# A change to a kernel

A Trainium2 kernel in raw Bass for eight cores. Each change is traced through the code before it is run; then its result is given, and at the end why.

## The inputs

From the reference program:

~~~python
kernel_name = 'mk_seq_postln_d1_jaxref_4096_76ff36'
def setup_inputs(seed: int = 0):
    np.random.seed(seed)
    _w = jnp.asarray
    def _L0_attn_setup():
        import jax, jax.numpy as jnp
        import numpy as np
        HIDDEN = 4096
        N_HEADS = 32
        N_KV_HEADS = 8
        HEAD_DIM = HIDDEN // N_HEADS
        N_REP = N_HEADS // N_KV_HEADS
        KV_DIM = N_KV_HEADS * HEAD_DIM
        def _kaiming_uniform(key, out_f, in_f):
            bound = 1.0 / np.sqrt(in_f)
            return jax.random.uniform(key, (out_f, in_f), jnp.float32, -bound, bound)
        def bitnet_linear(x, weight, scale_param):
            s = jnp.maximum(jnp.mean(jnp.abs(weight), axis=1), 1e-08)
            binary_w = jnp.sign(weight / s[:, None])
            y = jnp.einsum('bsi,oi->bso', x, binary_w)
            y = y * (s * scale_param)[None, None, :]
            return jnp.nan_to_num(y, nan=0.0, posinf=1000000.0, neginf=-1000000.0)
        key = jax.random.key(seed)
        ks = jax.random.split(key, 5)
        return {'hidden_states': jax.random.normal(ks[0], (1, 2048, HIDDEN), jnp.float32), 'q_weight': _kaiming_uniform(ks[1], HIDDEN, HIDDEN), 'q_scale': jnp.ones((HIDDEN,), jnp.float32), 'k_weight': _kaiming_uniform(ks[2], KV_DIM, HIDDEN), 'k_scale': jnp.ones((KV_DIM,), jnp.float32), 'v_weight': _kaiming_uniform(ks[3], KV_DIM, HIDDEN), 'v_scale': jnp.ones((KV_DIM,), jnp.float32), 'o_weight': _kaiming_uniform(ks[4], HIDDEN, HIDDEN), 'o_scale': jnp.ones((HIDDEN,), jnp.float32)}
    _L0_attn_in = _L0_attn_setup()
    def _L0_ffn_setup():
        import jax, jax.numpy as jnp
        import numpy as np
        B, S, D_IN, D_OUT = (2, 2048, 4096, 4096)
        E, K, R = (8, 2, 16)
        SCALING = 32.0 / 16.0
        key = jax.random.key(seed)
        ks = jax.random.split(key, 6)
        x = jax.random.normal(ks[0], (B, S, D_IN), dtype=jnp.float32)
        gate_w = jax.random.normal(ks[1], (E, D_IN), dtype=jnp.float32) * 0.02
        base_w = jax.random.normal(ks[2], (D_OUT, D_IN), dtype=jnp.float32) * 0.02
        base_b = jax.random.normal(ks[3], (D_OUT,), dtype=jnp.float32) * 0.02
        lora_A = jax.random.normal(ks[4], (E, R, D_IN), dtype=jnp.float32) * 0.02
        lora_B = jax.random.normal(ks[5], (E, D_OUT, R), dtype=jnp.float32) * 0.02
        return {'x': x, 'gate_w': gate_w, 'base_w': base_w, 'base_b': base_b, 'lora_A': lora_A, 'lora_B': lora_B}
    _L0_ffn_in = _L0_ffn_setup()
    _d = {
        "L0_attn_hidden_states": _L0_attn_in["hidden_states"],
        "L0_attn_q_weight": _L0_attn_in["q_weight"],
        "L0_attn_q_scale": _L0_attn_in["q_scale"],
        "L0_attn_k_weight": _L0_attn_in["k_weight"],
        "L0_attn_k_scale": _L0_attn_in["k_scale"],
        "L0_attn_v_weight": _L0_attn_in["v_weight"],
        "L0_attn_v_scale": _L0_attn_in["v_scale"],
        "L0_attn_o_weight": _L0_attn_in["o_weight"],
        "L0_attn_o_scale": _L0_attn_in["o_scale"],
        "L0_ffn_gate_w": _L0_ffn_in["gate_w"],
        "L0_ffn_base_w": _L0_ffn_in["base_w"],
        "L0_ffn_base_b": _L0_ffn_in["base_b"],
        "L0_ffn_lora_A": _L0_ffn_in["lora_A"],
        "L0_ffn_lora_B": _L0_ffn_in["lora_B"],
    }
    _x0 = _d["L0_attn_hidden_states"]
    _d["L0_attn_hidden_states"] = jax.random.normal(jax.random.fold_in(jax.random.key(seed), 1), (4, 4096, 4096), dtype=_x0.dtype)
    del _x0
    return _d
~~~

## The kernel

This version passes the check below. Parts that the changes do not touch are left out, as marked.

~~~python
import numpy as np
import ml_dtypes
from contextlib import ExitStack
import concourse.bass as bass
import concourse.mybir as mybir
from concourse.bass_utils import run_bass_kernel_spmd
F32 = mybir.dt.float32
BF16 = mybir.dt.bfloat16
AF = mybir.ActivationFunctionType
ALU = mybir.AluOpType
AX = mybir.AxisListType
BF = ml_dtypes.bfloat16
D = 4096
S = 4096
T = 2048
H = 32
HK = 8
HD = 128
NQT = 4
NP = 16
NG = 8
RSQ = float(1.0 / np.sqrt(HD))
NQF = float(-0.5 * np.sqrt(HD))
NKF = float(-0.5 / np.sqrt(HD))
GROUPS = [4, 5, 6, 7, 1, 2, 3, 0]
class Ctx:
    pass
def sem(c, name):
    return c.st.enter_context(c.nc.semaphore(name))
def sems(c, name, n):
    return [sem(c, f"{name}{j}") for j in range(n)]
def dma_no(n, ring):
    return 16 * (n // ring + 1)
def declare(c):
    nc, st = c.nc, c.st
    def inp(name, shape, dt=F32):
        return nc.dram_tensor(name, shape, dt, kind="ExternalInput")
    def scr(name, shape, dt=BF16):
        return nc.dram_tensor(name, shape, dt, kind="Internal")
# ... lines 40 to 52 left out
    c.y = nc.dram_tensor("y", [NQT, 32, 128, 512], F32, kind="ExternalOutput")
# ... lines 54 to 63 left out
    c.A = st.enter_context(nc.sbuf_tensor("A", [128, 106400], BF16))
    a = c.A.ap()
    af = a.bitcast(F32)
    def b16(off, n):
        return a[:, off // 2:off // 2 + n]
    def f32(off, n):
        return af[:, off // 4:off // 4 + n]
# ... lines 71 to 101 left out
    c.PS = st.enter_context(nc.psum_tensor("PS", [128, 4096], F32))
    ps = c.PS.ap()
    c.bank = [ps[:, 512 * j:512 * j + 512] for j in range(8)]
    c.ps = ps
class KV:
    W_EACH = 20
# ... lines 108 to 147 left out
    def pieces(self, gi):
        a = 64 + self.W_EACH * (gi - 1)
        all_ = list(range(a, min(a + self.W_EACH, 64 + 136))) if gi else []
        return all_[:5], all_[5:13], all_[13:]
    def tiles(self, gi):
        return [t for t in range(5 * (gi - 1), min(5 * gi, 32))] if gi else []
    def misc(self, gi, what, j=0):
        order = {0: ["sk"] + [("n", a) for a in range(8)] + ["sv"]}
        n = 0
        for g in range(NG):
            seq = order.get(g) or ((["sq"] if g >= 2 else []) + [("n", a) for a in range(8)])
            if g == gi:
                return n + seq.index((what, j) if what == "n" else what)
            n += len(seq)
        return n
    def square(self, kc):
        return self.wqb[kc - 4][:, 0:512] if kc in (4, 5) else self.ksq[kc % 4]
def kv_sp(c, kv, sy):
# ... lines 166 to 168 left out
    def load_x(gi, dc):
        n = gi * 32 + dc
        if n >= 3:
            sy.wait_ge(kv.xc, n - 2)
        sy.dma_start(kv.xst[n % 3], c.x.ap()[GROUPS[gi], dc, :, :]).then_inc(kv.xl[n % 3], 16)
# ... lines 174 to 196 left out
    for gi in range(NG):
# ... lines 198 to 200 left out
        for dp in range(16):
            if gi + 1 < NG:
                load_x(gi + 1, 2 * dp)
                load_x(gi + 1, 2 * dp + 1)
            if dp % 2 and dp // 2 < len(t):
                load_w(t[dp // 2])
def kv_act(c, kv, s):
    def cast_x(gi, dc):
        n = gi * 32 + dc
        s.wait_ge(kv.xl[n % 3], dma_no(n, 3))
        if gi >= 1:
            if dc // 2 < 15:
                s.wait_ge(kv.xf, 15 * (gi - 1) + dc // 2 + 1)
            else:
                s.wait_ge(kv.out, 16 * gi)
            if dc == 0 and GROUPS[gi - 1] in (1, 2, 3):
                s.wait_ge(kv.xs, 64 * GROUPS[gi - 1])
        s.activation(c.XG[:, dc, :], kv.xst[n % 3], AF.Copy).then_inc(kv.xc, 1)
# ... lines 219 to 239 left out
    def square_k(gi, ko):
        kc = 8 * gi + ko
        s.wait_ge(kv.kd, kc + 1)
        if kc >= 6:
            g4, k4 = (kc - 4) // 8, (kc - 4) % 8
            s.wait_ge(kv.mm, kv.misc(g4, "n", k4) + 1)
        s.activation(kv.square(kc), kv.kev[kc % 3], AF.Square).then_inc(kv.ka, 1)
    def evac_v(gi, vi):
        n = 16 * gi + 8 + vi
        s.wait_ge(kv.out, n + 1)
        pv = 2 * gi + vi // 4
        if pv:
            s.wait_ge(kv.vs, 16 * pv)
        hf, ts = vi % 2, (vi // 2) % 2
        s.activation(kv.vev[:, 4 * hf:4 * hf + 4, ts, :],
                     c.bank[n % 6].rearrange("p (a b) -> p a b", a=4), AF.Copy).then_inc(kv.va, 1)
    s.wait_ge(kv.cst, 80)
    s.activation(c.gtb, kv.gtf, AF.Copy).then_inc(kv.gtc, 1)
# ... lines 258 to 278 left out
    for gi in range(1, NG):
# ... lines 280 to 284 left out
        for k in range(4, 12):
            if k - 4 < len(b):
                take_w(b[k - 4])
            if k < 8:
# ... lines 289 to 291 left out
        for dp in range(16):
            if gi + 1 < NG:
                cast_x(gi + 1, 2 * dp)
                cast_x(gi + 1, 2 * dp + 1)
            if dp % 2 and dp // 2 < len(t):
                take_w(t[dp // 2])
        evac_v(gi, 5)
        evac_v(gi, 7)
def kv_pe(c, kv, t):
    def bank_free(n):
        m = n - 6
        if m < 0:
            return
        gi, k = m // 16, m % 16
        if k < 8:
            t.wait_ge(kv.kd, 8 * gi + k + 1)
        elif k % 2 == 0:
            t.wait_ge(kv.vd, 4 * gi + (k - 8) // 2 + 1)
        else:
            t.wait_ge(kv.va, 4 * gi + (k - 8) // 2 + 1)
    def mm(gi, k, dc):
        b = c.bank[(16 * gi + k) % 6]
        if k < 8:
            return t.matmul(b, kv.WK[:, dc, k * 128:k * 128 + 128], c.XG[:, dc, :],
                            start=(dc == 0), stop=(dc == 31))
        ts, hf = (k - 8) // 2, k % 2
        return t.matmul(b, c.XG[:, dc, ts * 128:ts * 128 + 128],
                        kv.WV[:, dc, hf * 512:hf * 512 + 512], start=(dc == 0), stop=(dc == 31))
    def misc_bank(m):
        if m >= 2:
            t.wait_ge(kv.mr, m - 1)
        return c.bank[6 + m % 2]
    def norm(gi, ko):
        kc = 8 * gi + ko
        t.wait_ge(kv.ka, kc + 1)
        b = misc_bank(kv.misc(gi, "n", ko))
        t.matmul(b, c.onesb, kv.square(kc), start=True, stop=True).then_inc(kv.mm, 1)
    def scale_kv(acc, m):
        b = misc_bank(m)
        for k in range(8):
            last = t.matmul(b[:, k:k + 1], acc[:, k * 128:k * 128 + 128], c.onesf[:, 0:1],
                            start=True, stop=True)
        last.then_inc(kv.mm, 1)
    def scale_q(gi, m):
        b = misc_bank(m)
        ts = kv.tiles(gi)
        t.wait_ge(kv.aq, ts[-1] + 1)
        for j, tl in enumerate(ts):
            last = t.matmul(b[:, j:j + 1], kv.absq[tl % 8], c.onesf[:, 0:1], start=True, stop=True)
        last.then_inc(kv.mm, 1)
# ... lines 342 to 367 left out
    def scale_v():
        t.wait_ge(kv.wabs, 64)
        scale_kv(kv.accv, kv.misc(0, "sv"))
# ... lines 371 to 380 left out
                scale_q(gi - 1, kv.misc(gi, "sq"))
            norm(gi, k - 4)
        by_dc(gi, [12, 13, 14, 15], free_x=True)
    scale_q(NG - 1, kv.misc(NG, ""))
def kv_dve(c, kv, v):
    parts = [0]
    steps = [0]
    def step(i):
        steps[0] += 1
        i.then_inc(kv.scl, 1)
    def sums(n):
        v.wait_ge(kv.wl[n % 3], dma_no(n, 3))
        src = kv.wst[n % 3].rearrange("p (o j) -> p o j", j=2)
        acc = (kv.acck if n < 32 else kv.accv)[:, (n % 2) * 512:(n % 2) * 512 + 512]
        if n % 32 < 2:
            v.tensor_reduce(acc, src, AX.X, ALU.add,
                            apply_absolute_value=True).then_inc(kv.wabs, 1)
            return
        v.wait_ge(kv.wabs, n)
        parts[0] += 1
        v.tensor_reduce(kv.tmp, src, AX.X, ALU.add, apply_absolute_value=True).then_inc(kv.tab, 1)
        v.wait_ge(kv.tab, parts[0])
        v.tensor_tensor(acc, acc, kv.tmp, ALU.add).then_inc(kv.wabs, 1)
    def piece(n):
        m = n - 64
        if m >= 128:
            return
        tl, q = m // 4, m % 4
        if q == 0:
            v.wait_ge(kv.wabs, n)
            if tl:
                v.wait_ge(kv.aq, tl)
        v.wait_ge(kv.wl[n % 3], dma_no(n, 3))
        v.tensor_reduce(kv.absp[:, :, q], kv.wst[n % 3].rearrange("p (d o j) -> p o d j", d=4, j=2),
                        AX.XY, ALU.add, apply_absolute_value=True).then_inc(kv.wabs, 1)
        if q == 3:
            v.wait_ge(kv.wabs, n + 1)
            if tl >= 8:
                v.wait_ge(kv.mm, kv.misc((tl - 8) // 5 + 2, "sq") + 1)
            v.tensor_reduce(kv.absq[tl % 8], kv.absp, AX.X, ALU.add).then_inc(kv.aq, 1)
    def evac_k(gi, ko):
        n, kc = 16 * gi + ko, 8 * gi + ko
        v.wait_ge(kv.out, n + 1)
        if kc >= 3:
            v.wait_ge(kv.ks[kc % 3], dma_no(kc - 3, 3))
            v.wait_ge(kv.ka, kc - 2)
        v.tensor_scalar(kv.kev[kc % 3], c.bank[n % 6], c.sk[:, ko:ko + 1], None,
                        ALU.mult).then_inc(kv.kd, 1)
    def evac_v(gi, vi):
        n = 16 * gi + 8 + vi
        v.wait_ge(kv.out, n + 1)
        pv = 2 * gi + vi // 4
        if pv:
            v.wait_ge(kv.vs, 16 * pv)
        v.tensor_copy(kv.vev[:, 0:4, (vi // 2) % 2, :],
                      c.bank[n % 6].rearrange("p (a b) -> p a b", a=4)).then_inc(kv.vd, 1)
    def norm_max(gi, ko):
        m = kv.misc(gi, "n", ko)
        v.wait_ge(kv.mm, m + 1)
        v.tensor_reduce(c.KM[:, ko * 8 + gi:ko * 8 + gi + 1], c.bank[6 + m % 2], AX.X,
                        ALU.max).then_inc(kv.mr, 1)
    def scale_kv(m, col, out):
        v.wait_ge(kv.mm, m + 1)
        v.tensor_scalar(c.tmp8, c.bank[6 + m % 2][:, 0:8], 1.0 / 4096.0, 1e-8, ALU.mult,
                        ALU.max).then_inc(kv.mr, 1)
        v.wait_ge(kv.mr, m + 1)
        step(v.tensor_tensor(out, c.tmp8, col, ALU.mult))
        v.wait_ge(kv.scl, steps[0])
    def scale_q(gi, m):
        ts = kv.tiles(gi)
        n = len(ts)
        v.wait_ge(kv.mm, m + 1)
        v.tensor_scalar(c.tmp8[:, 0:n], c.bank[6 + m % 2][:, 0:n], 1.0 / 4096.0, 1e-8, ALU.mult,
                        ALU.max).then_inc(kv.mr, 1)
        v.wait_ge(kv.mr, m + 1)
        step(v.scalar_tensor_tensor(c.sq[:, ts[0]:ts[0] + n], c.tmp8[:, 0:n], RSQ,
                                    c.qsc[:, ts[0]:ts[0] + n], ALU.mult, ALU.mult))
        v.wait_ge(kv.scl, steps[0])
    v.wait_ge(kv.cst, 80)
    v.wait_ge(kv.gtc, 1)
    for n in range(32):
        sums(n)
    scale_kv(kv.misc(0, "sk"), c.ksc, c.sk)
    for ko in range(6):
        evac_k(0, ko)
    sums(32)
    sums(33)
    for d2 in range(1, 16):
        sums(32 + 2 * d2)
        sums(33 + 2 * d2)
        if d2 >= 6 and d2 % 2 == 0:
            norm_max(0, d2 // 2 - 3)
    norm_max(0, 5)
    evac_k(0, 6)
    evac_k(0, 7)
    evac_v(0, 0)
    evac_v(0, 2)
    norm_max(0, 6)
    norm_max(0, 7)
    scale_kv(kv.misc(0, "sv"), c.vsc, c.sv)
    evac_v(0, 4)
    evac_v(0, 6)
    for gi in range(1, NG):
        a, b, t = kv.pieces(gi)
        for n in a:
            piece(n)
        for ko in range(4):
            evac_k(gi, ko)
        for k in range(4, 12):
            if k - 4 < len(b):
                piece(b[k - 4])
            if k < 8:
                evac_k(gi, k)
            elif k % 2 == 0:
                evac_v(gi, k - 8)
            if k == 4 and gi >= 2:
                scale_q(gi - 1, kv.misc(gi, "sq"))
            norm_max(gi, k - 4)
        for n in t:
            piece(n)
        evac_v(gi, 4)
        evac_v(gi, 6)
    scale_q(NG - 1, kv.misc(NG, ""))
    v.wait_ge(kv.mr, kv.misc(NG, "") + 1)
    v.tensor_reduce(c.tmp8, c.KM.rearrange("p (a b) -> p a b", a=8), AX.X,
                    ALU.max).then_inc(kv.nk, 1)
    v.wait_ge(kv.nk, 1)
    v.tensor_scalar(c.nk, c.tmp8, NKF, None, ALU.mult).then_inc(kv.nk, 1)
def kv_pool(c, kv, g):
    def store_w(n):
        m = n - 64
        g.wait_ge(kv.ws, n + 1)
        src = kv.wqb[m % 2]
        if m < 128:
            dst = c.WQS.ap()[m // 4, :, (m % 4) * 1024:(m % 4) * 1024 + 1024]
        elif m < 132:
            dst = c.LAS.ap()[:, (m - 128) * 1024:(m - 128) * 1024 + 1024]
        else:
            dst = c.LBS.ap()[:, (m - 132) * 1024:(m - 132) * 1024 + 1024]
        g.dma_start(dst, src).then_inc(kv.wst_done[m % 2], 16)
    def store_k(gi, ko):
        kc, gr = 8 * gi + ko, GROUPS[gi]
        g.wait_ge(kv.kd, kc + 1)
        g.dma_start(c.KS.ap()[ko, gr // 2, :, (gr % 2) * 512:(gr % 2) * 512 + 512],
                    kv.kev[kc % 3]).then_inc(kv.ks[kc % 3], 16)
    def store_v(gi, half):
        gr = GROUPS[gi]
        g.wait_ge(kv.vd, 4 * gi + 2 * half + 2)
        g.wait_ge(kv.va, 4 * gi + 2 * half + 2)
        c8 = (gr % 2) * 4 + half * 2
        g.dma_start(c.VS.ap()[:, gr // 2, :, c8 * 128:c8 * 128 + 256].rearrange("h p d -> p h d"),
                    kv.vev.rearrange("p h t d -> p h (t d)")).then_inc(kv.vs, 16)
    def store_x(gi):
        for j in range(4):
            g.wait_ge(kv.xc, 32 * gi + 8 * j + 8)
            g.dma_start(c.XB.ap()[GROUPS[gi] - 1, :, j * 4096:j * 4096 + 4096],
                        c.XG[:, 8 * j:8 * j + 8, :].rearrange("p a b -> p (a b)")
                        ).then_inc(kv.xs, 16)
    for ko in range(8):
        store_k(0, ko)
    store_v(0, 0)
    store_v(0, 1)
    for gi in range(1, NG):
        a, b, t = kv.pieces(gi)
        if GROUPS[gi] in (1, 2, 3):
            store_x(gi)
        for n in a:
            store_w(n)
        for ko in range(4):
            store_k(gi, ko)
        for k in range(4, 12):
            if k - 4 < len(b):
                store_w(b[k - 4])
            if k < 8:
                store_k(gi, k)
        store_v(gi, 0)
        for n in t:
            store_w(n)
        store_v(gi, 1)
    for kc in range(61, 64):
        g.wait_ge(kv.ks[kc % 3], dma_no(kc, 3))
    g.wait_ge(kv.vs, 16 * 2 * NG)
    for m in (134, 135):
        g.wait_ge(kv.wst_done[m % 2], dma_no(m, 2))
    g.wait_ge(kv.xs, 64 * 3)
class Fill:
    def __init__(self, kind, qt, x, n):
        self.kind, self.qt, self.x, self.n = kind, qt, x, n
class Plan:
    LEN = {"Q": 32, "N": 1, "D": 2, "SO": 1, "O": 32, "S1": 1, "S2": 1, "G": 32, "L": 32, "T": 4,
           "F": 33}
    TAKEN = {"Q": "qa", "N": "nr", "D": "dl", "SO": "so", "O": "rt", "F": "rt", "S1": "s1",
             "G": "gl", "L": "lw", "T": "lo"}
    def __init__(self):
        self.fills = []
        self.toks = []
        self.later = []
        self.now = 0
        self.n_ln = 0
        self.bank, self.before, self.recent = [], [], [None, None]
        self.open = None
        self.order()
        self.weights()
        self.count()
    def fill(self, kind, qt, x):
        f = len(self.fills)
        self.fills.append(Fill(kind, qt, x, self.LEN[kind]))
        bank = 1 - self.bank[f - 1 if self.open is None else self.open] if f else 0
        self.bank.append(bank)
        self.before.append(self.recent[bank])
        self.recent[bank] = f
        return f
    def mm(self, f, a, b):
        self.toks.append(("M", f, a, b))
        if b < self.fills[f].n:
            self.open = f
            return
        if self.open == f:
            self.open = None
        kind = self.fills[f].kind
        if kind in ("O", "F"):
            self.due(2, ("SQ", f))
            self.due(4, ("AC", f))
        elif kind == "D":
            self.due(2, ("AO", self.fills[f].x))
        elif kind == "G":
            self.due(1, ("GE", f))
            self.due(2, ("GX", f))
    def whole(self, kind, qt, x):
        f = self.fill(kind, qt, x)
        self.mm(f, 0, self.fills[f].n)
    def due(self, steps, tok):
        self.later.append((self.now + steps, tok))
    def step(self, n=1):
        for _ in range(n):
            self.now += 1
            ready = [x for x in self.later if x[0] <= self.now]
            self.later = [x for x in self.later if x[0] > self.now]
            for _, tok in ready:
                self.toks.append(tok)
    def ln(self, which, qt, do):
        self.toks.append(("LN", self.n_ln, which, qt, do))
        if which == 0:
            self.due(1, ("XB", self.n_ln, qt, do))
        self.n_ln += 1
    def side(self, q, u):
        fills, stats, rows = [], [], []
        if q == 0:
            return fills, stats, rows
        a = 15 if q == 1 else 13
        b = 19
        p = q - 1
        if u < a:
            for do in range(32 * u // a, 32 * (u + 1) // a):
                if q == 1:
                    fills.append(("SO", p, do))
                fills.append(("O", p, do))
        if u >= b:
            if u == b:
                fills += [("G", p, 0), ("L", p, 0)]
            n = 32 - b
            for do in range(32 * (u - b) // n, 32 * (u - b + 1) // n):
                fills.append(("F", p, do))
        if u == a or (u == 0 and q >= 2):
            k = (p, 0) if u else (p - 1, 1)
            stats = [("S1", *k), ("S2", *k)]
        if a <= u < b:
            at = [32 * (j - 10) // (16 * (b - a) - 10) for j in range(16 * (u - a), 16 * (u - a) + 17)]
            rows = [(0, p, range(max(at[j], 0), max(at[j + 1], 0))) for j in range(16)]
        elif q >= 2 and 1 <= u < a:
            at = [32 * j // (16 * (a - 1)) for j in range(16 * (u - 1), 16 * (u - 1) + 17)]
            rows = [(1, p - 1, range(at[j], at[j + 1])) for j in range(16)]
        return fills, stats, rows
    def order(self):
        self.whole("Q", 0, 0)
        self.whole("N", 0, 0)
        self.toks.append(("S", 0))
        last = 32 * NQT
        for i in range(last):
            q, u = i // 32, i % 32
            fills, stats, rows = self.side(q, u)
            todo = [(k, a, b) for k, a, b in fills]
            first, end = 0, 16
            if i + 1 < last:
                at = 0
                if u == 31:
                    at = len(todo) // 2
                todo.insert(at, ("Q", (i + 1) // 32, i + 1))
            total = sum(self.LEN[k] for k, _, _ in todo)
            if total <= 40:
                first, end = (5, 13) if u == 31 else (0, 13)
            done, at, cur, pos = 0, 0, None, 0
            n_step = None
            for p in range(NP):
                g = 16 * i + p
                if g + 1 < 16 * last:
                    self.toks.append(("S", g + 1))
                if i and p == 3:
                    self.whole("D", (i - 1) // 32, i - 1)
                if n_step == p:
                    self.whole("N", (i + 1) // 32, i + 1)
                if stats and p == 6:
                    for kind, qt, x in stats:
                        self.whole(kind, qt, x)
                quota = total if p >= end - 1 else max(0, total * (p - first + 1) // (end - first))
                while done < quota:
                    if cur is None:
                        kind, qt, x = todo[at]
                        at += 1
                        cur, pos = self.fill(kind, qt, x), 0
                    n = min(self.fills[cur].n - pos, quota - done)
                    self.mm(cur, pos, pos + n)
                    pos += n
                    done += n
                    if pos == self.fills[cur].n:
                        if self.fills[cur].kind == "Q":
                            n_step = min(p + 2, 15)
                        elif self.fills[cur].kind == "G":
                            self.due(4, ("T+", self.fills[cur].qt))
                        cur = None
                self.toks.append(("V", g))
                if rows:
                    which, qt, dos = rows[p]
                    for do in dos:
                        self.ln(which, qt, do)
                self.step()
                self.gate_turn()
        self.tail()
    def gate_turn(self):
        for j in range(len(self.toks) - 1, -1, -1):
            if self.toks[j][0] == "T+":
                qt = self.toks.pop(j)[1]
                self.whole("T", qt, 0)
                return
            if self.toks[j][0] in ("S", "M"):
                return
    def unit(self, kind, qt, x):
        f = self.fill(kind, qt, x)
        n = self.fills[f].n
        for a in range(0, n, 8):
            b = n if a + 16 > n else a + 8
            self.mm(f, a, b)
            self.step()
            if b == n:
                return
    def tail(self):
        self.step(3)
        self.whole("D", 3, 127)
        self.step(6)
        for do in range(32):
            if do == 1:
                self.whole("S1", 2, 1)
                self.whole("S2", 2, 1)
            if do >= 4:
                for j in range(32 * (do - 4) // 28, 32 * (do - 3) // 28):
                    self.ln(1, 2, j)
            self.unit("O", 3, do)
        self.step(6)
        self.whole("S1", 3, 0)
        self.whole("S2", 3, 0)
        for do in range(32):
            self.ln(0, 3, do)
            self.step()
        self.step(2)
        self.whole("G", 3, 0)
        self.unit("L", 3, 0)
        self.step(6)
        self.whole("T", 3, 0)
        for do in range(32):
            self.unit("F", 3, do)
        self.step(6)
        self.whole("S1", 3, 1)
        self.whole("S2", 3, 1)
        for do in range(32):
            self.ln(1, 3, do)
            self.step()
    def weights(self):
        self.wt = []
        self.wno = {}
        for f, x in enumerate(self.fills):
            if x.kind in ("Q", "O", "F", "L"):
                self.wno[f] = len(self.wt)
                self.wt.append(f)
        self.made = [self.fills[f].kind in ("O", "F") and self.fills[f].qt == 0 for f in self.wt]
        toks = []
        for tok in self.toks:
            toks.append(tok)
            if tok[0] == "M" and tok[1] in self.wno:
                nxt = self.wno[tok[1]] + 2
                n = self.fills[tok[1]].n
                if nxt < len(self.wt) and self.made[nxt]:
                    for j in range(-(-4 * tok[2] // n), -(-4 * tok[3] // n)):
                        toks.append(("WP", nxt, j))
        self.toks = toks
    def count(self):
        self.comp, self.taken, self.unitno = {}, {}, {}
        self.at = {}
        n = dict.fromkeys(["qa", "nr", "dl", "so", "rt", "s1", "s2", "gl", "lw", "lo"], 0)
        self.find = {}
        for j, tok in enumerate(self.toks):
            if tok[0] == "M":
                x = self.fills[tok[1]]
                if tok[3] < x.n:
                    continue
                f = tok[1]
                self.comp[f] = len(self.comp) + 1
                self.at["M", f] = j
                self.find[x.kind, x.qt, x.x] = f
                if x.kind == "S2":
                    n["s2"] += 1
                    self.taken[f] = ("st", 3 * n["s2"] - 1)
                else:
                    s = self.TAKEN[x.kind]
                    n[s] += 1
                    self.taken[f] = (s, n[s])
                    if x.kind in ("O", "F"):
                        self.unitno[f] = n[s] - 1
            elif tok[0] in ("S", "V", "LN"):
                self.at[tok[0], tok[1]] = j
            elif tok[0] == "WP":
                self.at["WP", tok[1], tok[2]] = j
        self.units = sorted(self.unitno, key=lambda f: self.unitno[f])
        self.lnno = {(t[2], t[3], t[4]): t[1] for t in self.toks if t[0] == "LN"}
        self.loads, self.stores, self.pieces = [0], [0], []
        self.loadno, self.storeno, self.pieceno = {}, {}, {}
        nl, ns, npc, nlo = [0] * 3, [0] * 3, 0, 0
        self.nsums = {}
        self.lorano = {}
        no = 0
        for w in range(len(self.wt)):
            s = w % 3
            if self.made[w]:
                self.pieceno[w] = npc
                npc += 4
                ns[s] += 1
                if self.fills[self.wt[w]].kind == "O":
                    self.nsums[w] = no
                    no += 4
                else:
                    self.lorano[w] = nlo
                    nlo += 1
            else:
                nl[s] += 1
            self.loadno[w], self.storeno[w] = nl[s], ns[s]
    def done(self, kind, qt, x):
        return self.comp[self.find[kind, qt, x]]
    def stat_no(self, which, qt):
        return (self.taken[self.find["S2", qt, which]][1] + 1) // 3
    def stats_before(self, u):
        x = self.fills[self.units[u - 1]]
        return self.done("S2", x.qt, "OF".index(x.kind))
    def bf16_before(self, n):
        return sum(1 for (which, _, _), m in self.lnno.items() if which == 0 and m < n)
class Tok:
    def __init__(self, c):
        w, r = c.WR, c.RS
        self.K = c.b16(w, 4096)
        self.V = c.b16(w + 8192, 4096)
        self.W = [c.b16(w + 16384 + 8448 * j, 4224).rearrange("p (a b) -> p a b", a=33)
                  for j in range(3)]
        w2 = w + 41728
        self.res = [c.f32(w2 + 2048 * j, 512) for j in range(3)]
        self.rt = [c.f32(w2 + 6144 + 2048 * j, 512) for j in range(2)]
        self.sq = c.f32(w2 + 10240, 512)
        self.acc1 = c.f32(w2 + 12288, 512)
        self.acc2 = c.f32(w2 + 14336, 512)
        self.mean = c.f32(w2 + 16384, 512)
        self.rstd = c.f32(w2 + 18432, 512)
        self.loww = c.b16(w2 + 20480, 512)
        self.absp = c.f32(w2 + 21504, 512).rearrange("p (o q) -> p o q", q=4)
        assert w2 + 21504 + 2048 <= w + 65536
        self.AO = [c.b16(w + 65536 + 32768 * j, 16384).rearrange("p (a b) -> p a b", a=32)
                   for j in range(2)]
        self.pt = [c.b16(r + 2048 * j, 1024) for j in range(4)]
        self.acc = [c.f32(r + 8192 + 4096 * j, 1024) for j in range(2)]
        self.accb = [c.b16(r + 16384 + 1024 * j, 512) for j in range(2)]
        self.qt = [c.b16(r + 18432 + 1024 * j, 512) for j in range(2)]
        self.qsq = c.b16(r + 20480, 512)
        self.rec = c.f32(r + 21504, 512)
        self.rin = [c.f32(r + 23552 + 2048 * j, 512) for j in range(2)]
        self.x1r = [c.f32(r + 27648 + 2048 * j, 512) for j in range(2)]
        self.wf = [c.f32(r + 31744 + 4096 * j, 1024) for j in range(2)]
        self.low = c.f32(r + 39936, 512)
        self.absq = [c.f32(r + 41984 + 512 * j, 128) for j in range(2)]
        assert r + 41984 + 1024 <= r + 44032
        self.fu = sem(c, "fill_done")
        self.qk = sem(c, "scores")
        self.ex = sem(c, "exp")
        self.pv = sem(c, "pv")
        self.ac = sem(c, "den_partial")
        self.dl = sem(c, "den_log")
        self.rc = sem(c, "den_recip")
        self.ao = sem(c, "att_out")
        self.q = sem(c, "q_scaled")
        self.qa = sem(c, "q_squared")
        self.nr = sem(c, "q_norm_max")
        self.ng = sem(c, "guard")
        self.so = sem(c, "wo_mean")
        self.so2 = sem(c, "wo_scale")
        self.rt_ = sem(c, "residual_row")
        self.sqd = sem(c, "row_squared")
        self.a2 = sem(c, "row_summed")
        self.s1 = sem(c, "mean")
        self.st = sem(c, "var_step")
        self.rl = sem(c, "var_log")
        self.rs = sem(c, "rstd")
        self.l1 = sem(c, "ln_centred")
        self.ln = sem(c, "ln_row")
        self.xb = sem(c, "x1_bf16")
        self.gl = sem(c, "gate_logits")
        self.gstep = sem(c, "gate_step")
        self.ge = sem(c, "gate_exp")
        self.lw = sem(c, "lora_low")
        self.lo = sem(c, "lora_weighted")
        self.wa = sem(c, "w_piece")
# ... lines 896 to 910 left out
def part_no(g):
    i, p = g // 16, g % 16
    return 16 * i + (1 if p < 2 else 2 if p < 4 else p - 1)
def tk_loads(pl):
    out = []
    at = pl.at
    for w, f in enumerate(pl.wt):
        free = at["M", pl.wt[w - 3]] if w >= 3 else -1
        if pl.made[w]:
            for j in range(4):
                n = pl.pieceno[w] + j
                out.append((-1 if n < 2 else n, "WF", w, j))
            if pl.fills[f].kind == "F":
                out.append((free, "WL", w, 0))
        else:
            out.append((free, "W", w, 0))
    order = [(w, j) for t in pl.toks if t[0] == "WP" for w, j in [t[1:3]]]
    out = [(at["WP", *order[k - 2]] if o == "WF" and k >= 2 else k, o, w, j) for k, o, w, j in out]
    for n in range(128):
        i, blk = (n // 4) * 4, n % 4
        g = 16 * (i - 1) + 4 * blk + 3
        out.append((at["S", g] if i else -1, "K", n, 0))
        out.append((at["V", g] if i else -1, "V", n, 0))
    for qt in range(1, NQT):
        for j in range(4):
            out.append((at["M", pl.find["Q", qt - 1, 32 * qt - 1]], "X", qt, j))
    for v, f in enumerate(pl.units):
        free = at["M", pl.units[v - 3]] if v >= 3 else -1
        if pl.fills[f].kind == "F":
            free = max(free, at["LN", pl.lnno[0, pl.fills[f].qt, pl.fills[f].x]])
        out.append((free, "R", v, 0))
    for (which, qt, do), n in pl.lnno.items():
        free = at["M", pl.find["OF"[which], qt, do]]
        if n >= 2:
            free = max(free, at["LN", n - 2])
        out.append((free, "L", n, (which, qt, do)))
    return sorted(out, key=lambda x: x[0])
def tk_sp(c, tk, pl, sy):
    def slot_free(w):
        if w >= 3:
            sy.wait_ge(tk.fu, pl.comp[pl.wt[w - 3]])
            if pl.made[w - 3]:
                sy.wait_ge(tk.ws[w % 3], 16 * pl.storeno[w - 3])
# ... lines 954 to 1020 left out
def tk_pe(c, tk, pl, t):
    def weight_ready(f):
        w = pl.wno[f]
        if pl.made[w]:
            t.wait_ge(tk.wa, pl.pieceno[w] + 4)
            if pl.fills[f].kind == "F":
                t.wait_ge(tk.ll, 16 * (pl.lorano[w] + 1))
        else:
            t.wait_ge(tk.wl[w % 3], 16 * pl.loadno[w])
        return tk.W[w % 3]
    def fill(f, a, b):
        x = pl.fills[f]
        k, out = x.kind, c.bank[6 + pl.bank[f]]
        if a == 0 and pl.before[f] is not None:
            name, val = pl.taken[pl.before[f]]
            t.wait_ge(tk.by[name], val)
        AO = tk.AO[x.qt % 2]
        if k in ("Q", "O", "F", "L"):
            W = tk.W[pl.wno[f] % 3]
            if a == 0:
                weight_ready(f)
                if k == "O":
                    t.wait_ge(tk.ao, 32 * x.qt + 32)
                elif k != "Q":
                    t.wait_ge(tk.xb, 32 * x.qt + 32)
            for j in range(a, b):
                if k == "Q" and x.qt and j % 8 == 0:
                    t.wait_ge(tk.xl[j // 8], 16 * x.qt)
                if j == 32:
                    t.wait_ge(tk.lo, x.qt + 1)
                rhs = c.XG[:, j, :] if k == "Q" else tk.loww if j == 32 else AO[:, j, :]
                last = t.matmul(out, W[:, j, :], rhs, start=(j == 0), stop=(j == x.n - 1))
        elif k == "N":
            t.wait_ge(tk.qa, x.x + 1)
            last = t.matmul(out, c.onesb, tk.qsq, start=True, stop=True)
        elif k == "D":
            t.wait_ge(tk.ac, 16 * x.x + 16)
            t.matmul(out, c.onesb, tk.accb[0], start=True, stop=False)
            last = t.matmul(out, c.onesb, tk.accb[1], start=False, stop=True)
        elif k == "SO":
            t.wait_ge(tk.wq, x.x + 1)
            last = t.matmul(out[:, 0:1], tk.absq[x.x % 2], c.onesf[:, 0:1], start=True, stop=True)
        elif k in ("S1", "S2"):
            v = pl.unitno[pl.find["OF"[x.x], x.qt, 31]]
            t.wait_ge(tk.a2, v + 1)
            last = t.matmul(out, c.onesf, tk.acc1 if k == "S1" else tk.acc2, start=True, stop=True)
        elif k == "G":
            t.wait_ge(tk.xb, 32 * x.qt + 32)
            for j in range(4 * a, 4 * b):
                m, dc = j // 32, j % 32
                last = t.matmul(out[:, 8 * m:8 * m + 8], AO[:, dc, 128 * m:128 * m + 128],
                                c.gtb[:, 8 * dc:8 * dc + 8], start=(dc == 0), stop=(dc == 31))
        elif k == "T":
            t.wait_ge(tk.gstep, 8 * (x.qt + 1))
            for m in range(4):
                last = t.transpose(out.bitcast(BF16)[:, 128 * m:128 * m + 128],
                                   c.w8x[:, 128 * m:128 * m + 128], c.idb)
        if b == x.n:
            last.then_inc(tk.fu, 1)
    for tok in pl.toks:
        if tok[0] == "M":
            fill(*tok[1:4])
        elif tok[0] == "S":
# ... lines 1084 to 1091 left out
            for j in range(2):
                cc = 2 * p + j
                last = t.matmul(c.bank[2 * (g % 2) + j], tk.K[:, cc * 128:cc * 128 + 128],
                                tk.qt[i % 2], start=True, stop=True)
            last.then_inc(tk.qk, 1)
        elif tok[0] == "V":
# ... lines 1098 to 1104 left out
            for j in range(2):
                cc = 2 * p + j
                last = t.matmul(c.bank[4 + i % 2], tk.V[:, cc * 128:cc * 128 + 128],
                                tk.pt[g % 4][:, 512 * j:512 * j + 512],
                                start=(cc == 0), stop=(cc == 31))
            last.then_inc(tk.pv, 1)
def tk_act(c, tk, pl, s):
    def took(f):
        s.wait_ge(tk.fu, pl.comp[f])
        return c.bank[6 + pl.bank[f]]
    for tok in pl.toks:
        if tok[0] == "S":
# ... lines 1117 to 1186 left out
def tk_dve(c, tk, pl, v):
# ... lines 1188 to 1190 left out
    def took(f):
        v.wait_ge(tk.fu, pl.comp[f])
        return c.bank[6 + pl.bank[f]]
    def add_up(g):
        i, p = g // 16, g % 16
# ... lines 1196 to 1213 left out
    for tok in pl.toks:
        if tok[0] == "V":
            add_up(tok[1])
        elif tok[0] == "AO":
# ... lines 1218 to 1221 left out
            if qt >= 2 and h == 0:
                v.wait_ge(tk.fu, pl.done("F", qt - 2, 31))
            v.scalar_tensor_tensor(tk.AO[qt % 2][:, h, :], c.bank[4 + i % 2],
                                   c.sv[:, h // 4:h // 4 + 1], tk.rec, ALU.mult,
                                   ALU.mult).then_inc(tk.ao, 1)
        elif tok[0] == "M" and tok[3] == pl.fills[tok[1]].n:
            f = tok[1]
            x = pl.fills[f]
            if x.kind == "N":
# ... lines 1231 to 1239 left out
                v.scalar_tensor_tensor(c.negu[:, i % 2:i % 2 + 1], c.nm, NQF,
                                       c.nk[:, kvh:kvh + 1], ALU.mult,
                                       ALU.add).then_inc(tk.ng, 1)
            elif x.kind == "SO":
                b = took(f)
                if x.x:
# ... lines 1246 to 1267 left out
            elif x.kind == "S1":
                b = took(f)
                if n_ln[0]:
                    v.wait_ge(tk.ln, n_ln[0])
                v.tensor_scalar(tk.mean, b, 1.0 / 4096.0, None, ALU.mult).then_inc(tk.s1, 1)
                v.wait_ge(tk.s1, n_st[0] + 1)
                v.tensor_tensor(tk.rstd, tk.mean, tk.mean, ALU.mult).then_inc(tk.st, 1)
# ... lines 1275 to 1355 left out
        elif tok[0] == "WP":
# ... lines 1357 to 1367 left out
            if j == 3:
                v.wait_ge(tk.wd, m + 1)
                if do >= 2:
                    v.wait_ge(tk.fu, pl.done("SO", 0, do - 2))
                v.tensor_reduce(tk.absq[do % 2], tk.absp, AX.X, ALU.add).then_inc(tk.wq, 1)
def tk_pool(c, tk, pl, g):
# ... lines 1374 to 1401 left out
    for j in range(3):
        g.wait_ge(tk.ws[j], 16 * max(pl.storeno[w] for w in range(len(pl.wt)) if w % 3 == j))
def build_program():
    nc = bass.Bass("TRN2", target_bir_lowering=False)
# ... lines 1406 to 1413 left out
            def _(e):
                kv_sp(c, kv, e)
            @blk.scalar
            def _(e):
                kv_act(c, kv, e)
            @blk.tensor
            def _(e):
                kv_pe(c, kv, e)
            @blk.vector
            def _(e):
                kv_dve(c, kv, e)
            @blk.gpsimd
            def _(e):
                kv_pool(c, kv, e)
# ... lines 1428 to 1431 left out
            def _(e):
                tk_sp(c, tk, pl, e)
            @blk.scalar
            def _(e):
                tk_act(c, tk, pl, e)
            @blk.tensor
            def _(e):
                tk_pe(c, tk, pl, e)
            @blk.vector
            def _(e):
                tk_dve(c, tk, pl, e)
            @blk.gpsimd
            def _(e):
                tk_pool(c, tk, pl, e)
    nc.finalize()
    return nc
def bit_rows(w):
    w = np.asarray(w, np.float32).reshape(32, 128, 4, 4, 2, 128)
    return np.ascontiguousarray(w.transpose(0, 2, 5, 3, 1, 4)).reshape(32, 4, 128, 1024)
def kv_rows(w):
    w = np.asarray(w, np.float32).reshape(2, 512, 16, 2, 128)
    return np.ascontiguousarray(w.transpose(2, 0, 4, 1, 3)).reshape(16, 2, 128, 1024)
def kernel(L0_attn_hidden_states, L0_attn_q_weight, L0_attn_q_scale,
# ... lines 1455 to 1476 left out
    for core in range(8):
        xs = np.roll(hs[core // 2], -T * (core % 2), axis=0)
        xt = np.ascontiguousarray(xs.reshape(NG, 512, 32, 128).transpose(0, 2, 3, 1))
        in_maps.append(dict(shared, x=xt))
    nc = build_program()
    res = run_bass_kernel_spmd(nc, in_maps, core_ids=list(range(8)))
# ... lines 1483 to 1489 left out
~~~

## The check

Each version is built for the chip and then run in the instruction-level simulator with its race detector on. The run must end, and the outputs must be finite and agree with the reference within bounds. A version can fail by a data race, a semaphore race, a deadlock, NaN or inf, wrong values, a read of memory that it has not written, or a refusal by the build. The simulator fills memory that was never written with NaN and refuses most reads of bytes that still belong to an earlier tile. The race detector takes semaphore waits and drains, with what follows from them, as order. Queue order serves between TensorE's matmuls and transposes, except in the row-tile case below; on another engine it does not order a compute instruction's write after an earlier compute instruction's read, whatever the distance. It also counts as data races, when nothing orders them, two engines on one PSUM bank and 32-partition quadrant, reads included; two matmuls from different row tiles of one tiling mode into one bank and quadrant; and two Pool instructions in which different Q7 cores both read or both write the same 16 partitions, the cores being counted from each operand's start partition. A wait on an engine's compute instruction covers its earlier compute instructions. Most reads of SBUF or PSUM bytes last written under another tensor's name are refused, padding included.

## Change 1, to the kernel above

~~~diff
--- before.py
+++ after.py
@@ -578,14 +578,14 @@
         self.now = 0
         self.n_ln = 0
         self.bank, self.before, self.recent = [], [], [None, None]
-        self.open = None
+        self.open, self.closed = None, 0
         self.order()
         self.weights()
         self.count()
     def fill(self, kind, qt, x):
         f = len(self.fills)
         self.fills.append(Fill(kind, qt, x, self.LEN[kind]))
-        bank = 1 - self.bank[f - 1 if self.open is None else self.open] if f else 0
+        bank = 1 - (self.closed if self.open is None else self.bank[self.open])
         self.bank.append(bank)
         self.before.append(self.recent[bank])
         self.recent[bank] = f
@@ -595,8 +595,8 @@
         if b < self.fills[f].n:
             self.open = f
             return
-        if self.open == f:
-            self.open = None
+        if self.open in (f, None):
+            self.open, self.closed = None, self.bank[f]
         kind = self.fills[f].kind
         if kind in ("O", "F"):
             self.due(2, ("SQ", f))
@@ -632,8 +632,6 @@
         p = q - 1
         if u < a:
             for do in range(32 * u // a, 32 * (u + 1) // a):
-                if q == 1:
-                    fills.append(("SO", p, do))
                 fills.append(("O", p, do))
         if u >= b:
             if u == b:
@@ -692,6 +690,9 @@
                     self.mm(cur, pos, pos + n)
                     pos += n
                     done += n
+                    if (q == 1 and at < len(todo) and todo[at][0] == "O"
+                            and pos - n < 16 <= pos < self.fills[cur].n):
+                        self.whole("SO", todo[at][1], todo[at][2])
                     if pos == self.fills[cur].n:
                         if self.fills[cur].kind == "Q":
                             n_step = min(p + 2, 15)
~~~

### Trace

1. The diff, hunk by hunk.
 - `Plan.__init__`: adds `self.closed`, initially 0.
 - `fill`: the bank (PSUM 6 or 7) becomes `1 - closed` when nothing is open, otherwise `1 - bank[open]`. The `if f else 0` goes.
 - `mm`: on completion, if `open` is `f` or None, `open` becomes None and `closed` takes f's bank.
 - `side`: the q == 1 list no longer holds ("SO", p, do).
 - `order`: after a chunk of the current fill crosses position 16 without finishing it, and the next todo entry is an "O", a whole "SO" is issued. This touches banks 6/7, `tk.fu`, `tk.so`, `tk.wq` and `absq`.

2. Initial bank. The first fill, Q 0, now gets 1 - 0 = 1, bank 7, where it had bank 6. Later code reads `c.bank[6 + pl.bank[f]]` in `fill` and `took`, so the swap is uniform. `before` is None for the first fill of each bank, hence no `taken` wait. The kv phase used banks 6 and 7 equally through `misc_bank`; its last reader is the DVE `scale_q(NG - 1, ...)`. The lines between the two blocks in `build_program` are left out, but both banks had a None first fill before as well (Q 0 and N 0), so the phase boundary is needed equally for each. Closed.

3. Open and closed by hand. A whole fill with nothing open: `mm(f, 0, n)` has b == n, so `open` stays None and `closed` = bank[f]. The next fill takes the other bank, as before. With an O open in bank 0: a nested whole fill takes bank 1, its `mm` sees `open` = O, neither f nor None, so nothing changes. A second nested fill also takes bank 1, with `before` = the first nested one. When the O ends, `closed` = 0 and the next fill takes bank 1, whose `before` is the nested fill. In the old code `fill` used `bank[f - 1]`, the most recently created fill, which after a nested one would be the nested fill's bank 1, giving bank 0 next, the bank of the O just finished. So the new rule alternates by completion.

4. Can a fill be placed in the bank of one that is allocated but not yet run? In `order`, `cur = self.fill(...)` is followed at once by `n = min(..., quota - done)` with done < quota, so n >= 1 and `mm` runs: either `open` is set or the fill closes. No other fill can fall between. Can two partial fills be open together? Only `cur` and `unit` run partial ones; `unit` is only in `tail`, where every `cur` is finished because quota = total from p = end - 1. Closed.

5. `before` must be complete and its taken value reachable. `taken` numbering is in `count`, by token order of completion. For a nested fill in bank 1 whose `before` is an earlier bank 1 fill, that one is complete, since the only incomplete fill is in bank 0. For an O's successor in bank 1, `before` is the last nested fill. Fine.

6. Does the consumer of `before` stand earlier in token order than its need? SO's consumer runs at its completing M token on DVE, printed as `elif x.kind == "SO": b = took(f)`. O's evacuation `TAKEN` "rt" also belongs to its M token. PE waiting on `so` for the following fill depends on DVE reaching the SO token. PE is in token order and DVE walks the same list, so a wait on a token earlier in the list is satisfiable unless that token waits on something later.

7. The SO insertion: which do? q == 1, `todo[at]` is the next entry, since `at` was already incremented when `cur` was taken. A chunk crosses 16 when pos - n < 16 <= pos < fills[cur].n. For a 32-long cur this occurs exactly once unless one chunk covers 16 and 32 together, when pos == n and the condition fails. So the question: is SO skipped for some do, and is SO issued for do 0?

8. Quotas at q = 1. Here a = 15, u < 15, 32 fills: per u two or three O. u = 0: 32*0//15 = 0 to 32//15 = 2, so O 0 and O 1. todo = [Q 33, O 0, O 1] with Q inserted at 0. total = 96 > 40, so first, end = 0, 16. quota(p) = 96*(p+1)//16 = 6(p+1). Cur Q: chunks 6, 12, 18: at p = 2 pos = 18, pos - n = 12 < 16, next is O 0: SO 0 issued. Then Q 24, 30, 32 with remainder 4 on O 0; O 0 pos 4, 10, 16: pos - n = 10 < 16 <= 16 < 32, next O 1: SO 1. O 1 has no successor, so at == len(todo). All do at u = 0 are covered.

9. u with three O: 32*7//15 = 14, 32*8//15 = 17, so u = 7 has O 14..16. total = 128, quota 8(p+1): Q pos 8, 16 gives SO 14 at p = 1; each later O crosses at 16 too: SO 15, SO 16. The maximum chunk is 8, so no chunk spans 16 to 32. Last trip u = 14: 32*14//15 = 29, to 32: O 29..31, covered. Every O at q == 1 has a predecessor, because Q is at index 0 for u != 31. Q 32 at u = 31 of q = 0 has no O. So all 32 SO exist once, and `find["SO", 0, do]` resolves.

10. At u 19 and above in q = 1, todo holds G, L and F; no "O", so nothing is issued. For q = 2 the guard excludes it. SO in q = 1 has p = q - 1 = 0, matching qt 0 in `done("SO", 0, do - 2)`. Old totals counted SO 1 each; new ones do not; `total <= 40` cannot change sides at 96.

11. `weights`: `wt` lists Q, O, F, L in fill order; SO insertion changes nothing there. WP tokens for weight number nxt = wno + 2 are emitted after M tokens of the fill two earlier, four pieces spread over its 32 matmuls, `-(-4*a//n)` to `-(-4*b//n)`. Does SO do come after all four pieces of O do? Weight order Q 33, O 0, O 1, Q 34, O 2, ... The pieces of O 0 are spread over the fill two before, Q 32's successor order: ..., L? At i = 32, the previous weight before Q 33 is Q 32. So O 0's pieces come with Q 32, done in u = 31 of q = 0. SO 0 inside Q 33 comes later: fine.

12. O 1's pieces come with Q 33, complete before O 0; SO 1 is within O 0 after. O 2's pieces come with O 0... order Q 33, O 0, O 1, Q 34, O 2: two before O 2 is O 1. SO 2 falls within Q 34. Generally SO do falls half way through the fill just before O do, and its pieces end with the fill before that. The WP tokens appended after O 1's last M are before Q 34's M tokens. So `t.wait_ge(tk.wq, x.x + 1)` waits on a reduction earlier in token order.

13. DVE side of WP j == 3: `if do >= 2: v.wait_ge(tk.fu, pl.done("SO", 0, do - 2))`. WP 3 of O do is emitted in fill wno - 2; SO do - 2 lies in the fill before O do - 2. For do = 2: within O 1; SO 0 inside Q 33: earlier. For do = 16 (three-O step): weights O 14, 15, 16; fill O 14 holds the pieces; SO 14 is in the preceding Q: earlier. For do = 15: pieces with the Q, SO 13 before: earlier. For do = 1: no wait. Is SO do - 2 always earlier? It sits one fill before O do - 2, and O do - 2 is at or before wno - 2. Yes.

14. The nesting and bank: SO in the bank opposite cur. In u = 0: Q 33 in bank b, SO 0 in 1 - b. p == 3 also issues D 31 as a whole fill in 1 - b, with `before` = SO 0; `taken` is ("so", 1), and DVE's SO work, at its token, precedes D's. D's `due(2)` AO consumer is later; N at `n_step` has `before` D or SO or O, satisfied by "dl" on its M token. Then O 0, bank 1 - b after Q closes, waits on `before`, SO or D. N during O 0 is in b, `before` Q: taken by "qa", consumed at Q's M token. Could qa be held by something later? Q's squaring does not need N of its own. Fine.

15. O's scaling needs `so2` from SO. O do's evacuation lies at its M completion; SO do precedes it by half a fill, and with `if x.x:` partly left out lines of DVE. A possible hazard is DVE overwriting the scale column of SO do while O do - 1 is not yet evacuated: SO do now comes before O do - 1 completes, whereas earlier SO do followed O do - 1's completion. The printed stub is `if x.x:` with lines 1246 on left out. The likely wait there names O do - 1's evacuation, `rt` or the like, or SO's previous step.

16. What would each form give? If that wait were on O do - 1's evacuation, its token now comes after SO do. DVE would wait on `rt_`, which needs O do - 1's fill. PE issues SO then continues O do - 1's matmuls in b without needing DVE's SO, apart from D or N in 1 - b, whose `before` is SO. For do = 1, O 0 spans p 5 to 10 and N at `n_step` = 7 falls before or after SO 1: Q ends at p = 5, so n_step is 7. O 0 at p = 5 has pos 4, at p = 6 pos 10, at p = 7 N is issued first, then pos 16 and SO 1. SO 1's `before` is N. No whole fill follows in that bank before O 0 ends.

17. Yet DVE also handles V tokens (`add_up`), which feed `ac` and exps; PE's V and S proceed on ACT's exp, with `pt` four deep possibly freed by `ac`. If DVE blocks at SO 1 on O 0's `rt_`, it would wait for its own later instruction, since DVE evacuates O 0 at a later token, and a hang would appear. Whether this exists rests on the left-out lines 1246 to 1267. `c.so` columns and `tmp` sizes are not printed, so it stays undecided.

18. Sync across has_written: SO writes start=True in the opposite bank, and the Trainium skill's PSUM page states `first_mm` clears bits of its whole bank; the open fill is in the other bank, so its partial sum is kept. Closed.

19. `tk_loads` uses `at["M", pl.wt[w-3]]` and `at["WP", ...]`, all recomputed from tokens. `at["M", f]` is defined at completion. Closed.

20. Weighing: banks, counts, coverage of all 32 SO and WP order hold on the printed lines. The riskiest is the new SO do before O do - 1's evacuation, whose guard `if x.x:` is cut; if it awaits O do - 1's row, a hang could follow. No printed line shows that failure. The forecast leans to a pass, with a hang as the chief alternative.

Verdict before the run: it passes the check (chance of passing: 57 in 100).

### Result

The version passed the check. It also gave the right result on a Trainium2 chip.

## Why change 1 passed

A near version deadlocked:

~~~text
DeadlockException: Deadlock detected!
simulate(): machine quiescent with 5 timeline(s) still parked — deadlock:
  Core 0: PE waits for DVE, DVE waits for PE.
  Core 0: PE is stuck at I-28786 (EventSemaphore, just before kernel.py:1065): w_abs_tile (Sem161) is 2 and must be >= 3. DVE I-54440 (TensorReduce, kernel.py:1375) would add 1, but comes 16 instructions after I-54424, where DVE is stuck; 29 more instructions would add to it.
[cut]
~~~

From that version to this one:

~~~diff
--- before.py
+++ after.py
@@ -674,6 +674,4 @@
                 if g + 1 < 16 * last:
                     self.toks.append(("S", g + 1))
-                if i == 32 and p == 2:
-                    self.whole("SO", 0, 0)
                 if i and p == 3:
                     self.whole("D", (i - 1) // 32, i - 1)
@@ -693,7 +691,7 @@
                     pos += n
                     done += n
-                    x = self.fills[cur]
-                    if x.kind == "O" and q == 1 and x.x < 31 and pos - n < 16 <= pos < x.n:
-                        self.whole("SO", x.qt, x.x + 1)
+                    if (q == 1 and at < len(todo) and todo[at][0] == "O"
+                            and pos - n < 16 <= pos < self.fills[cur].n):
+                        self.whole("SO", todo[at][1], todo[at][2])
                     if pos == self.fills[cur].n:
                         if self.fills[cur].kind == "Q":
~~~

The wait that the near version could not pass is `t.wait_ge(tk.wq, x.x + 1)` on PE. SO 2 needs `w_abs_tile` at 3, so the fourth piece of O 2 must come earlier in the token list. `weights` emits those pieces with the fill two weights earlier (`nxt = self.wno[tok[1]] + 2`). The order is Q 33, O 0, O 1, Q 34, O 2, so O 2's pieces come with O 1.

The near version issued SO `x.x + 1` half way through every O of that quarter but the last, so SO 2 fell inside O 1. O 1's chunks end at 2, 8, 14, 20, 26, 32: SO 2 follows the chunk ending at 20, and piece 3 follows the one ending at 26. PE waited at 2 for 3. DVE had the reduction 16 instructions further on and was stuck first, likely in `took(f)` for SO 2, which PE had not issued; the message does not name that wait. The "29 more" agrees: 2 + 1 + 29 = 32 tiles.

The new test, `todo[at][0] == "O"`, uses only the fill directly before O `do` in the same step. That is one weight before it, while the pieces come two before. SO 2 moves into Q 34, after all of O 2's pieces. The deciding rule is from the code: both engines walk one token list, so a wait on a later token hangs if the other engine is itself stuck before that token.

The trace in hindsight. The forecast was right. Step 12 decided it: "two before O 2 is O 1. SO 2 falls within Q 34", with the general form that SO sits one fill before its O and the pieces end with the fill before that.

False words, the first two corrected inside their own steps. Step 12, "O 2's pieces come with O 0": they come with O 1. Step 14, "N at `n_step` has `before` D or SO or O": in that step N follows Q 33 in bank b. Step 15, "SO do precedes it by half a fill": SO `do` stands about half a fill before O `do` starts, and so about one and a half fills before O `do` completes and is evacuated. Its words "SO do now comes before O do - 1 completes" hold only where O `do - 1` is in the same step; for the first O of a step, SO lies in the Q, after O `do - 1` has completed.

Steps 15 to 17 rested on left-out lines and a guessed `if x.x:` wait. The passing run settles that no hang or detected race arises there, but does not show which wait stands in those lines. Step 20 ranked that guess as riskiest; the near run shows the `tk.wq` wait was the live risk.

To carry over. When a fill is moved earlier in a token list that several engines walk, place the tokens that produce its operand in the same list, and check across step boundaries that the last of them still precedes the moved fill.
